# A change to a kernel

A Trainium2 kernel in raw Bass. Each change is traced through the code before it is run; then its result is given, and at the end why.

## The inputs

From the reference program:

~~~python
kernel_name = 'mk_conv_attn_hybrid_d2_conv_nhwc256_r2_b9772a'
~~~

The reference program's inputs, by name, type and shape:

~~~text
x: float32 [8, 32, 32, 128]
L0_conv_dw1: float32 [128]
L0_conv_pw1: float32 [128, 128]
L0_conv_b1: float32 [128]
L0_conv_dw2: float32 [128]
L0_conv_pw2: float32 [128, 128]
L0_conv_b2: float32 [128]
L0_conv_gamma: float32 [1]
L1_attn_W_in: float32 [584, 128]
L1_attn_conv_w: float32 [320, 4]
L1_attn_conv_b: float32 [320]
L1_attn_dt_bias: float32 [8]
L1_attn_A_log: float32 [8]
L1_attn_Dp: float32 [8]
L1_attn_gnorm_w: float32 [256]
L1_attn_norm_w: float32 [128]
L1_attn_W_out: float32 [128, 256]
L1_ffn_router_w: float32 [8, 128]
L1_ffn_w1: float32 [8, 341, 128]
L1_ffn_w2: float32 [8, 128, 341]
L1_ffn_w3: float32 [8, 341, 128]
~~~

## The kernel

This version passes the check below. Parts that the changes do not touch are left out, as marked.

~~~python
import concourse.bass as bass
from concourse import mybir
from contextlib import ExitStack
def conv_attn_ssm_moe(nc, x, xT, dw1, pw1, b1, dw2, pw2, b2, gamma, w_zdt, w_xbc, conv_w, conv_b,
                      dt_bias, a_log, d_skip, gnorm_w, norm_w, w_outT, routerT, w1T, w3T, w2T, out):
    fp32, bf16, f32r = mybir.dt.float32, mybir.dt.bfloat16, mybir.dt.float32r
    ALU, ACT, AX = mybir.AluOpType, mybir.ActivationFunctionType, mybir.AxisListType
    P = 128
    TILES = x.shape[0] // P
    NT = 8
    SEQ = NT * P
    C = x.shape[1]
    H, HD, NS = 8, 32, 32
    DI = H * HD
    TAPS = 4
    LAG = 6
    ATANH = [1.0, 0.33333157962211934, 0.20012429465084794, 0.1398064909942622, 0.14087686162896493]
    E, TOP = 8, 2
    HID = w1T.shape[2]
    HC = [(P * k, min(P, HID - P * k)) for k in range(-(-HID // P))]
    TOKENS = TILES * P
    SPLIT = 6
    PARTS = (SPLIT * NT, TILES - SPLIT * NT)
    REGION = [tiles * P + P for tiles in PARTS]
    FIRST_ROW = [0, E * REGION[0] + E * P]
    COUNT = [TOP * tiles + E for tiles in PARTS]
    FIRST_SLOT = [0, COUNT[0]]
    SLOTS = sum(COUNT)
    ROWS = FIRST_ROW[1] + E * REGION[1] + E * P
    ROW = C + 2
    GROUP = 4
    DIGITS = GROUP + 2
    PAD = TOP * TOKENS
    LN_EPS, RMS_EPS, FLT_EPS = 1e-5, 1e-5, 1.1920928955078125e-07
    ctx = ExitStack()
    with ctx:
        def sb(name, shape, dt=fp32):
            return ctx.enter_context(nc.sbuf_tensor(name, shape, dt))
        def ps(name, shape, dt=fp32):
            return ctx.enter_context(nc.psum_tensor(name, shape, dt))
        def sem(name):
            return ctx.enter_context(nc.semaphore(name))
# ... lines 43 to 47 left out
        HP = P // 2
        pickm = sb("pickm", [P, 16, HP], bf16)
        pick = sb("pick", [P, 16, P], bf16)
        mhalf = sb("mhalf", [P, 2])
# ... lines 52 to 60 left out
        XT, X = sb("XT", [P, SEQ]), sb("X", [P, NT, C])
        QH, QL = sb("QH", [P, 2, SEQ], f32r), sb("QL", [P, 2, SEQ], f32r)
        V = sb("V", [P, NT, C])
        PR, PT = sb("PR", [P, SEQ]), sb("PT", [P, SEQ])
        NM, RS, RG = sb("NM", [P, NT]), sb("RS", [P, NT]), sb("RG", [P, NT])
        TA = sb("TA", [P, NT, C])
        BN = sb("BN", [P, NT, 6])
        MV = sb("MV", [P, NT, 2])
        st = sb("st", [P, 2, 7, 4])
        XN = sb("XN", [P, 2, C])
        TR = sb("TR", [P, NT, C])
        XNT = sb("XNT", [P, 2 * P])
        XBC = sb("XBC", [P, 3, TAPS - 1 + SEQ])
        CV, TH = sb("CV", [P, 3, 2 * P]), sb("TH", [P, 3, 2 * P])
        SX = sb("SX", [P, 2, 3, 2 * P])
        CTP = sb("CTP", [P, 2, 2 * P])
        TZ = sb("TZ", [P, 2, DI])
        SZ = sb("SZ", [P, 3, 2, DI])
        dts = sb("dts", [P, 10, 2, H])
        DT = sb("DT", [P, 2, 2, H])
        CT = sb("CT", [P, 2, 2, H])
        ECUM, ETOT, DEC = (sb(n, [P, 2, 2, H]) for n in ("ECUM", "ETOT", "DEC"))
# ... lines 83 to 86 left out
        XDT = sb("XDT", [P, 2, DI + HD])
        XW, YO, Y2 = (sb(n, [P, DI]) for n in ("XW", "YO", "Y2"))
        YG = sb("YG", [P, DI])
        BNAT, GT = sb("BNAT", [P, P]), sb("GT", [P, P])
        ED, M = sb("ED", [P, H, P]), sb("M", [P, H, P])
        ST, STE = sb("ST", [P, DI]), sb("STE", [P, DI])
        SQ, SS = sb("SQ", [P, DI]), sb("SS", [P, 1])
        RY = sb("RY", [P, 2, 2])
        YT = sb("YT", [P, 2, P])
# ... lines 96 to 98 left out
        NMN = sb("NMN", [P, 2, NT])
        XA = sb("XA", [P, TOP, NT, ROW])
        rT = sb("rT", [P, E])
        XR, LR = (sb(n, [P, NT, E]) for n in ("XR", "LR"))
        RB = sb("RB", [P, E])
        LG, PB, SA = (sb(n, [P, NT, E]) for n in ("LG", "PB", "SA"))
        OHS = sb("OHS", [P, NT, E], bf16)
        PM = sb("PM", [P, TOP, NT, E])
        OH = sb("OH", [P, TOP, NT, E])
        M8 = sb("M8", [P, NT, 8])
        IX = sb("IX", [P, NT, 8], mybir.dt.uint32)
        IXF = sb("IXF", [P, NT, TOP])
        r8 = sb("r8", [P, 6, NT])
        OFF, OFFE = sb("OFF", [P, E]), sb("OFFE", [P, E])
        iota8, ebase = sb("iota8", [P, E]), sb("ebase", [P, 2, E])
        TOK = sb("TOK", [P, NT])
        SLF = sb("SLF", [P, TOP, NT])
        SL = sb("SL", [P, TOP, NT], mybir.dt.uint32)
        ZT = XA[:].rearrange("p a t c -> p (a t) c")
        ZI = sb("ZI", [P, 2, E], mybir.dt.uint32)
        pidx = sb("pidx", [P, 1])
        NTE, CTE = sb("NTE", [P, E]), sb("CTE", [P, E])
        NTI = sb("NTI", [P, E], mybir.dt.int32)
        itile = sb("itile", [P, SLOTS])
        GE = [a[:, 0:n * E].rearrange("p (t e) -> p t e", e=E) for a, n in zip((TA[:].rearrange("p t c -> p (t c)"), SX[:].rearrange("p a m t -> p (a m t)")), COUNT)]
        TB = sb("TB", [P, 3, SLOTS])
        EXPERT = sb("EXPERT", [P, SLOTS + DIGITS])
        DIGS = sb("DIGS", [P, SLOTS + 1])
        TBI = sb("TBI", [P, 2, SLOTS + 1], mybir.dt.int32)
        W1, W3 = sb("W1", [P, E * HID]), sb("W3", [P, E * HID])
        W2 = sb("W2", [P, E, len(HC), C])
        GX = sb("GX", [P, GROUP, ROW])
        GXT = TA[:, 0:2, :]
        HP3 = P * len(HC)
        SH = XT[:, 0:2 * HP3].rearrange("p (a h) -> p a h", a=2)
        WS = XBC[:].rearrange("p m t -> p (m t)")[:, 0:4 * HID].rearrange("p (a w h) -> p a w h", a=2, w=2)
        HT = V[:].rearrange("p t c -> p (t c)")[:, 0:2 * len(HC) * P].rearrange("p (a k t) -> p a k t", a=2, t=P)
        YE = sb("YE", [P, GROUP, C])
        DIX = sb("DIX", [P, GROUP, 1], mybir.dt.uint32)
        GATE = sb("GATE", [P, GROUP, 1])
        xg = nc.dram_tensor("rows_by_expert", [ROWS, ROW], fp32, kind="Internal").ap()
        zt = nc.dram_tensor("padding_rows", [E * P, ROW], fp32, kind="Internal").ap()
        yg = nc.dram_tensor("results_by_choice", [PAD + 2 * E * P, C], fp32, kind="Internal").ap()
        pX, pY = ps("pX", [P, 2 * 512]), ps("pY", [P, 2 * 512])
        pa, pb, pc, pd = (ps(n, [P, 512]) for n in ("pa", "pb", "pc", "pd"))
        S = {}
        wide = lambda a, k: a[:, k * SEQ:(k + 1) * SEQ]
        rows_ = XA[:].rearrange("p a t c -> p (a t c)")
        heads = lambda a: a[:].rearrange("p h t -> p (h t)")
        Y01 = [[PR[:], PT[:]], [heads(ED), heads(M)], [TR[:].rearrange("p t c -> p (t c)"), X[:].rearrange("p t c -> p (t c)")],
               [rows_[:, 0:SEQ], rows_[:, SEQ:2 * SEQ]]]
        Y01 = [[a.rearrange("p (t c) -> p t c", c=C) for a in two] for two in Y01]
        def s(name):
            if name not in S:
                S[name] = sem(name)
            return S[name]
        def upto(eng, name, base, c):
            if not isinstance(base, int):
                eng.wait_ge(s(name), base + c)
            elif base + c > 0:
                eng.wait_ge(s(name), min(base + c, TILES))
        def rows_written(c_, b):
            n = b // NT + 1
            return (s(f"scattered{c_}"), 16 * NT * n) if n <= SPLIT else (s(f"late{c_}"), 16 * NT * (n - SPLIT))
        def apart(eng):
            eng.sem_inc(s("apart"), 1)
        class Steps:
            def __init__(self, eng, name, base, c, tiles, per_tile):
                self.eng, self.sem, self.n = eng, s(name), 0
                self.start, self.total = base * per_tile + c * per_tile, tiles * per_tile
            def did(self, ins, last=False):
                self.n += 1
                assert self.n < self.total
                if last:
                    ins.then_inc(self.sem, self.total - self.n + 1)
                    self.n = self.total
                else:
                    ins.then_inc(self.sem, 1)
            def settle(self):
                self.eng.wait_ge(self.sem, self.start + self.n)
            def then(self, ins, last=False):
                self.did(ins, last)
                self.settle()
        def there(base, c):
            return not isinstance(base, int) or 0 <= base + c < TILES
        def experts_of(eng, t):
            packed = eng.value_load(TBI[0:1, 1, bass.ds(t, 1)], min_val=0, max_val=E ** DIGITS - 1)
            return [packed // E ** j % E for j in range(DIGITS)]
        block = ctx.enter_context(nc.Block())
        def batches(eng, step):
            for i in range(TILES + NT):
                step(i // NT * NT, i % NT)
        PIECES = {1: 0, 2: 1, 3: 2, 4: 3}
        LATE_ROWS = {g: (2 * (g - 5), 2 * (g - 5) + 1) for g in range(5, 5 + NT)}
        TABLE = {25: 0, 27: 1, 29: 2, 31: 3, 33: 4, 35: 5}
        LEAD, TURN = 13, FIRST_SLOT[1] // GROUP - 1
        GROUPS = SLOTS // GROUP
        ADDS = {TURN + 5 + b: b for b in range(SPLIT)}
        HALF = NT * C // 2
        def slot_groups(eng, group, between):
            for g in range(LEAD):
                group(g * GROUP)
                between(g)
            with eng.Fori(LEAD * GROUP, (TURN - 1) * GROUP + 1, GROUP) as t:
                group(t)
            for g in range(TURN, GROUPS):
                group(g * GROUP)
                between(g)
        NLOAD = 1 + 4 + 2 + 3 + 3 + 2 + 1 + 1
        @block.sync
        def _(sp):
            def load(dst, src):
                sp.dma_start(dst, src).then_inc(s("loaded"), 16)
# ... lines 212 to 235 left out
            def load_expert(dst, src):
                sp.dma_start(dst, src).then_inc(s("experts_loaded"), 16)
# ... lines 238 to 246 left out
            def load_xT(n):
                sp.wait_ge(s("v_ps"), n * NT)
                sp.dma_start(XT[:], xT[n * P:n * P + P, :]).then_inc(s("xT_loaded"), 16)
# ... lines 250 to 255 left out
            def fill_up(p_, experts):
                sp.wait_ge(s("zi_ready"), p_ + 1)
                for x_ in experts:
                    first = FIRST_ROW[p_] + x_ * REGION[p_]
                    row = sp.value_load(ZI[0:1, p_, x_:x_ + 1], min_val=first, max_val=first + REGION[p_] - P)
                    sp.dma_start(xg[bass.ds(row, P), :], zt[x_ * P:x_ * P + P, :]).then_inc(s("filled_up"), 16)
            def rows_complete(p_):
                sp.wait_ge(s("table_ready"), p_ + 1)
                for c_ in range(TOP):
                    sp.wait_ge(*rows_written(c_, (SPLIT - 1) * NT if p_ == 0 else TILES - NT))
                sp.wait_ge(s("filled_up"), 16 * E * (p_ + 1))
            def fetch(t, j):
                row = sp.value_load(TBI[0:1, 0, bass.ds(t + j, 1)], min_val=0, max_val=ROWS - P)
                if not (isinstance(t, int) and t == 0):
                    sp.wait_ge(s("gxt_ps"), t + j + 1 - GROUP)
                    sp.wait_ge(s("dix_ready"), t + j + 1 - GROUP)
                sp.dma_start(GX[:, j, :], xg[bass.ds(row, P), :]).then_inc(s(f"gx{j}_loaded"), 16)
            def fetches(t):
                for j in range(GROUP):
                    fetch(t, j)
            def results_written(slots):
                for j in range(GROUP):
                    sp.wait_ge(s(f"ye{j}_scattered"), 16 // GROUP * slots)
            def y_load(b, h):
                for c_ in range(TOP):
                    first = b * NT * P + h * NT // 2 * P + c_ * TOKENS
                    src = yg[first:first + NT // 2 * P, :].rearrange("(t p) c -> p t c", p=P)
                    sp.dma_start(Y01[b % len(Y01)][c_][:, h * NT // 2:(h + 1) * NT // 2, :], src).then_inc(s(f"y{b % len(Y01)}{h}_loaded"), 16)
# ... lines 284 to 314 left out
        def _(pe):
            mm = nc.tensor.matmul
            def project_q(halves):
                for h in halves:
                    mm(pX[:, 512 * h:512 * h + 512], pw1s[:], XT[:, 512 * h:512 * h + 512], start=True, stop=True).then_inc(s("q_ps"), NT // 2)
            def project_v():
                for j in range(NT):
                    last = mm(pX[:, P * j:P * j + P], XT[:, P * j:P * j + P], pw2s[:], start=True, stop=True)
                last.then_inc(s("v_ps"), NT)
            def step(base, i):
                o, k, e, d = i - 1, i - LAG, i - LAG - 1, i - 5
                fa, fb = i - 3, i - 4
# ... lines 327 to 330 left out
                if there(base, o):
# ... lines 332 to 335 left out
                    for j in range(NT):
                        last = nc.tensor.transpose(pY[:, P * j:P * j + P], PR[:, P * j:P * j + P], ident[:])
                    last.then_inc(s("pT_ps"), 1)
                if there(base, i):
                    upto(pe, "q_ready", base, NT)
# ... lines 341 to 360 left out
                if there(base, e):
# ... lines 362 to 370 left out
                    for m in range(2):
                        last = mm(y_heads[:, 4 * m:4 * m + 4, 0:HD], SX[:, (e // 2) % 2, m, P * (e % 2):P * (e % 2) + P], diagD[:, m, :], start=False, stop=True, skip_group_check=True)
                    last.then_inc(s("ydiag_ps"), 1)
                if there(base, k):
                    upto(pe, "bc_ready", base, k + 1)
                    upto(pe, "t_ready", base, o)
                    for m in range(3):
                        last = nc.tensor.transpose(pa[:, P * m:P * m + P], SX[:, par, m, tk], ident[:])
                    mm(pa[:, 3 * P:4 * P], SX[:, par, 2, tk], CTP[:, par, tk], start=True, stop=True, skip_group_check=True).then_inc(s("xs_ready"), 1)
                if there(base, k):
                    upto(pe, "ct3_ready", base, k + 1)
# ... lines 382 to 490 left out
            pe.wait_ge(s("consts"), 1)
            batches(pe, step)
            pe.wait_ge(s("experts_loaded"), 16 * 5)
            pe.wait_ge(s("table_ready"), 1)
            def x_T(t, j):
                j, t = j % GROUP, t + j // GROUP * GROUP
                pe.wait_ge(s(f"gx{j}_loaded"), t * 4 + 16)
                nc.tensor.transpose(pa[:, 0:P], GX[:, j, 0:C], ident[:]).then_inc(s("gxt_ps"), 1)
            def hidden(n, par, between):
                pe.wait_ge(s("gxt_ready"), n)
                pe.wait_ge(s("w1_ready"), n)
                for k, (h0, hn) in enumerate(HC):
                    last = mm(pX[0:hn, 512 * par + P * k:512 * par + P * k + P], WS[:, par, 0, h0:h0 + hn], GXT[:, par, :], start=True, stop=True, skip_group_check=True)
                last.then_inc(s("h1_ps"), 1)
                between()
                pe.wait_ge(s("w3_ready"), n)
                for k, (h0, hn) in enumerate(HC):
                    last = mm(pY[0:hn, 512 * par + P * k:512 * par + P * k + P], WS[:, par, 1, h0:h0 + hn], GXT[:, par, :], start=True, stop=True, skip_group_check=True)
                last.then_inc(s("h3_ps"), 1)
            def result(n, par, expert):
                pe.wait_ge(s("hh_ready"), n)
                if not isinstance(n, int) or n > 2:
                    pe.wait_ge(s("ye_ready"), n - 2)
                else:
                    pe.wait_ge(s("st_ready"), TILES)
                    pe.wait_ge(s("yo_ready"), TILES)
                    pe.wait_ge(s("t2_ready"), TILES)
                for k, (h0, hn) in enumerate(HC):
                    last = mm((pd, pb)[par][:, 0:C], HT[0:hn, par, k, :], W2[0:hn, bass.ds(expert, 1), k, :], start=k == 0, stop=k == len(HC) - 1)
                last.then_inc(s("y_ps"), 1)
            def group(t):
                experts = experts_of(pe, t)
                for j in range(GROUP):
                    def between():
                        if not (isinstance(t, int) and t + j == SLOTS - 1):
                            x_T(t, j + 1)
                    hidden(t + j + 1, j % 2, between)
                    if not (isinstance(t, int) and t + j == 0):
                        result(t + j, (j - 1) % 2, experts[j])
            def between(g):
                if g in PIECES:
                    step(TILES + NT, PIECES[g])
                if g == TURN - 1:
                    pe.wait_ge(s("table_ready"), 2)
            for name in ("gT_ready", "t_ready", "bnat_ready", "expD_ready", "nm_ready", "xdt_ready"):
                pe.wait_ge(s(name), TILES)
            x_T(0, 0)
            slot_groups(pe, group, between)
            result(SLOTS, 1, experts_of(pe, SLOTS)[0])
        @block.scalar
        def _(act):
            A = nc.scalar.activation
            for dst, src in ((pcol[:, 4:5], gamma.rearrange("(a n) -> a n", a=1).broadcast_to([P, 1])), (pcol[:, 0:1], dw1.rearrange("(p a) -> p a", a=1)), (pw1s[:], pw1), (pcol[:, 2:3], b1.rearrange("(p a) -> p a", a=1)),
                             (pcol[:, 1:2], dw2.rearrange("(p a) -> p a", a=1)), (pw2s[:], pw2)):
                act.dma_start(dst, src).then_inc(s("q_loaded"), 16)
            def take_q(base, halves):
                for h in halves:
                    q = slice(512 * h, 512 * h + 512)
                    act.wait_ge(s("q_ps"), base + NT // 2 + NT // 2 * h)
                    A(QH[:, base // NT % 2, q], pX[:, q], ACT.Identity, bias=pcol[:, 2:3]).then_inc(s("qh_ready"), NT // 2)
            def step(base, i):
                o, k, e, d = i - 1, i - LAG, i - LAG - 1, i - 5
                fa, fb = i - 3, i - 4
# ... lines 554 to 556 left out
                if there(base, o):
                    upto(act, "pT_ps", base, o + 1)
                    upto(act, "o_ps", base, o)
                    A(PT[:], pY[:], ACT.Copy).then_inc(s("pt_act"), 1)
# ... lines 561 to 564 left out
                if front_b:
                    for j in range(2):
                        upto(act, "z_ps", base, fb + j + 1)
                        upto(act, "sz_ready", base, fb)
                        A(TZ[:, j, :], (pb, pd)[j][:, 0:DI], ACT.Tanh).then_inc(s("tz_ready"), 1)
                if i == 7 and there(base, -NT):
                    upto(act, "rstd2_first", base, 0)
# ... lines 572 to 578 left out
                if front_a and base == 0:
                    upto(act, "norm_ready", base, fa + 2)
                    upto(act, "xnT_ps", base, fa)
                    for j in range(2):
                        last = A(XN[:, j, :], TA[:, fa % NT + j, :], ACT.Identity, bias=st[:, (fa // 2) % 2, 5, 2 + j:3 + j], scale=st[:, (fa // 2) % 2, 4, 2 + j:3 + j])
                    last.then_inc(s("xn_ready"), 2)
                if there(base, i):
                    upto(act, "nm_ready", base, i + 1)
                    upto(act, "pT_ps", base, i)
                    upto(act, "rg_ready", base, i - 1)
                    A(PR[:], pX[:], ACT.Exp, bias=NM[:, i:i + 1], accum_out=RS[:, i:i + 1]).then_inc(s("exp_ready"), 1)
                if i % 2 == 0 and there(base, k):
                    upto(act, "sx_ready", base, k + 2)
                    A(CTP[0:NS, kpar, :], SX[NS:2 * NS, kpar, 2, :], ACT.Copy).then_inc(s("bc_ready"), 2)
                if there(base, k):
                    upto(act, "xs_ready", base, k + 1)
# ... lines 595 to 611 left out
                if there(base, e):
                    upto(act, "yg_ready", base, e + 1)
                    upto(act, "sst_ready", base, e)
                    A(SQ[:], YG[:], ACT.Square, accum_out=SS[:]).then_inc(s("ss_ready"), 1)
                if there(base, k):
                    upto(act, "d_ps", base, k + 1)
# ... lines 618 to 630 left out
                if front_b:
                    upto(act, "t2_ready", base, fb - 6)
                    for j in range(2):
                        last = A(TR[:, fb % NT + j, :], TA[:, fb % NT + j, :], ACT.Identity, bias=st[:, (fb // 2) % 2, 5, j:j + 1], scale=st[:, (fb // 2) % 2, 6, j:j + 1])
                    last.then_inc(s("tr_ready"), 2)
                if i in (4, 6) and there(base, NT):
                    take_q(base + NT, [i // 6])
# ... lines 638 to 665 left out
            def normed(base, tiles):
                for j in tiles:
                    last = A(XA[:, 0, j, 0:C], T2[:, base + j, :], ACT.Identity, bias=rs2[:, 2, j:j + 1], scale=rs2[:, 1, j:j + 1])
                last.then_inc(s("xa_ready"), len(tiles))
# ... lines 670 to 672 left out
            act.wait_ge(s("masks"), 1)
            batches(act, step)
            def rows_T(n, par):
                act.wait_ge(s("gxt_ps"), n)
                A(GXT[:, par, :], pa[:, 0:P], ACT.Copy).then_inc(s("gxt_ready"), 1)
            def weights(par, expert):
                A(WS[:, par, 0, :], W1[:, bass.ds(expert * HID, HID)], ACT.Copy).then_inc(s("w1_ready"), 1)
            def silu(n, par):
                act.wait_ge(s("h1_ps"), n)
                A(SH[:, par, :], pX[:, 512 * par:512 * par + HP3], ACT.Silu).then_inc(s("silu_ready"), 1)
            def gate(t, j):
                n = t + j + 1
                act.wait_ge(s("y_ps"), n)
                act.wait_ge(s("dix_ready"), n)
                if not (isinstance(t, int) and t == 0):
                    act.wait_ge(s(f"ye{j}_scattered"), t * 4)
                A(YE[:, j, :], (pd, pb)[j % 2][:, 0:C], ACT.Copy, scale=GATE[:, j, 0:1]).then_inc(s("ye_ready"), 1)
            def group(t):
                experts = experts_of(act, t)
                for j in range(GROUP):
                    if not (isinstance(t, int) and t + j == SLOTS - 1):
                        weights((j + 1) % 2, experts[j + 2])
                        rows_T(t + j + 2, (j + 1) % 2)
                    silu(t + j + 1, j % 2)
                    if j >= 2:
                        gate(t, j - 2)
                    elif not (isinstance(t, int) and t == 0):
                        gate(t - GROUP, GROUP + j - 2)
            A(SQ[:, 0:1], SQ[:, 0:1], ACT.Silu)
            act.wait_ge(s("experts_loaded"), 16 * 5)
            act.wait_ge(s("table_ready"), 1)
            weights(0, experts_of(act, 0)[1])
            rows_T(1, 0)
            def store(b, h):
                tiles = slice(b * NT + h * NT // 2, b * NT + (h + 1) * NT // 2)
                act.dma_start(out.rearrange("(t p) c -> p t c", p=P)[:, tiles, :], T2[:, tiles, :]).then_inc(s("stored"), 16)
            def between(g):
                if g in PIECES:
                    step(TILES + NT, PIECES[g])
                if g == TURN - 1:
                    act.wait_ge(s("table_ready"), 2)
                if g - 1 in ADDS:
                    act.wait_ge(s("added"), 2 * ADDS[g - 1] + 2)
                    for h in range(2):
                        store(ADDS[g - 1], h)
            slot_groups(act, group, between)
            for j in (2, 1):
                gate(SLOTS - GROUP, GROUP - j)
            for b in range(GROUPS - TURN - 6, TILES // NT):
                for h in range(2):
                    act.wait_ge(s("added"), 2 * b + h + 1)
# ... lines 724 to 726 left out
        def _(pool):
# ... lines 728 to 731 left out
            for t, v in ((wx[:, DI + 2 * NS:], 0.0), (CTP[:], 0.0), (XBC[:, :, 0:TAPS - 1], 0.0), (CT3[:], 0.0),
                         (ST[:], 0.0), (XDT[:, :, DI:], 0.0), (ones[:], 1.0), (onesb[:], 1.0), (mhalf[:], -0.5)):
                g.memset(t, v)
            g.memset(tri[:], 1.0)
# ... lines 736 to 777 left out
            SPREAD = {(3, 3): (0, 1), (4, 2): (2, 3), (5, 2): (4, 5, 6, 7), (7, 2): (8, 9, 10), (0, 2): (11, 12), (1, 2): (13, 14, 15)}
            LATE = {(3, 3): (0, 1), (4, 2): (2, 3), (5, 2): (4, 5, 6, 7, 8), (6, 3): (9, 10, 11, 12), (7, 2): (13, 14, 15)}
            norming = {}
            def norm_for_experts(base, a, b):
# ... lines 782 to 796 left out
                last.then_inc(s("rstd2_ready" if b == NT else "rstd2_first"), NT)
            def step(base, i):
                o, k, e = i - 1, i - LAG, i - LAG - 1
                fn = i - 2
                par, half = (k // 2) % 2, k % 2
                b = base - (2 if i > 2 else 3) * NT
                def scatters(place):
                    if b >= 0 and (b < TILES - 2 * NT or i > 2) and b < TILES - NT:
                        for j in (SPREAD if b < TILES - 2 * NT else LATE).get((i, place), ()):
                            scatter_rows(b, j)
# ... lines 807 to 830 left out
                if there(base, e):
# ... lines 832 to 834 left out
                    g.tensor_scalar(RY[:, 0, 0:1], SS[:], 1.0 / DI, RMS_EPS, ALU.mult, ALU.add).then_inc(s("sst_ready"), 1)
                    upto(pool, "sst_ready", base, e + 1)
                    g.tensor_tensor(RY[:, 1, 0:1], RY[:, 0, 0:1], mhalf[:, 0:1], ALU.pow).then_inc(s("ry_ready"), 1)
                scatters(2)
                if i == 6 and there(base, -NT):
# ... lines 840 to 846 left out
                if i % 2 == 0 and there(base, fn):
                    mean, var = MV[:, fn % NT:fn % NT + 2, 0], MV[:, fn % NT:fn % NT + 2, 1]
                    upto(pool, "mv_ready", base, fn + 2)
                    steps = Steps(pool, "norm_steps", base, fn, 2, 2)
                    upto(pool, "tr_ready", base, fn)
                    apart(pool)
                    g.tensor_scalar(st[:, (fn // 2) % 2, 0, 0:2], var, 1.0, LN_EPS, ALU.mult, ALU.add)
                    g.tensor_scalar(NMN[:, (base + fn) // NT % 2, fn % NT:fn % NT + 2], mean, -1.0, 0.0, ALU.mult, ALU.add)
                    steps.then(g.tensor_scalar(st[:, (fn // 2) % 2, 0, 2:4], var, 1.0 + FLT_EPS, LN_EPS * FLT_EPS, ALU.mult, ALU.add))
                    steps.then(g.tensor_tensor(st[:, (fn // 2) % 2, 4, 0:4], st[:, (fn // 2) % 2, 0, 0:4], mhalf[:, 0:1].broadcast_to([P, 4]), ALU.pow), True)
                    apart(pool)
                    g.tensor_scalar(st[:, (fn // 2) % 2, 6, 0:2], st[:, (fn // 2) % 2, 4, 0:2], 1.0, 1.0, ALU.mult, ALU.add)
# ... lines 859 to 865 left out
            def bias_x(base, h):
                pool.wait_ge(s(f"x{h}_loaded"), 2 * base + 16)
                g.tensor_tensor(X[:, 4 * h:4 * h + 4, :], X[:, 4 * h:4 * h + 4, :], b2b[:, None, :].broadcast_to([P, 4, C]), ALU.add).then_inc(s("x_biased"), 4)
            def scatter_rows(b, j):
                g.indirect_dma_start(xg, bass.IndirectOffsetOnAxis(ap=SL[:, j // NT, j % NT:j % NT + 1], axis=0), XA[:, j // NT, j % NT, :], None).then_inc(rows_written(j // NT, b)[0], 16)
            pool.wait_ge(s("loaded"), 16 * NLOAD)
            pool.wait_ge(s("b2_scaled"), 1)
            bias_x(0, 0)
            bias_x(0, 1)
            batches(pool, step)
            def put(t, j):
                pool.wait_ge(s("ye_ready"), t + j + 1)
                apart(pool)
                g.indirect_dma_start(yg, bass.IndirectOffsetOnAxis(ap=DIX[:, j, :], axis=0), YE[:, j, :], None).then_inc(s(f"ye{j}_scattered"), 16)
            def group(t):
                for j in range(GROUP):
                    put(t, j)
            def between(g):
                if g in PIECES:
                    step(TILES + NT, PIECES[g])
                for j in LATE_ROWS.get(g, ()):
                    scatter_rows(TILES - NT, j)
            slot_groups(pool, group, between)
        @block.vector
        def _(dve):
            v = nc.vector
            tt, ts, stt = v.tensor_tensor, v.tensor_scalar, v.scalar_tensor_tensor
            def take_ql(base, halves):
                for h in halves:
                    q = slice(512 * h, 512 * h + 512)
                    dve.wait_ge(s("qh_ready"), base + NT // 2 + NT // 2 * h)
                    stt(QL[:, base // NT % 2, q], pX[:, q], pcol[:, 2:3], QH[:, base // NT % 2, q].bitcast(fp32), ALU.add, ALU.subtract).then_inc(s("q_ready"), NT // 2)
            bc = lambda a: a[:, :, None].broadcast_to([P, NT, E])
            routing = {}
            def logits(base):
                routing[base - NT] = Steps(dve, "route_steps", base, -NT, NT, 4)
                upto(dve, "rstd2_ready", base, 0)
                tt(LG[:], LR[:], bc(rs2[:, 1, :]), ALU.mult)
                routing[base - NT].did(tt(SA[:], bc(rs2[:, 3, :]), RB[:, None, :].broadcast_to([P, NT, E]), ALU.mult))
            def centred(b):
                routing[b].settle()
                routing[b].did(tt(LG[:], LG[:], SA[:], ALU.add))
            def logits_max(b):
                routing[b].settle()
                routing[b].did(v.tensor_reduce(r8[:, 0, :], LG[:], AX.X, ALU.max))
            def below(b):
                routing[b].settle()
                tt(LG[:], LG[:], bc(r8[:, 0, :]), ALU.subtract).then_inc(s("lsub_ready"), NT)
            def sums(b):
                upto(dve, "pexp_ready", b, NT)
                routing[b].did(v.tensor_reduce(r8[:, 1, :], PB[:], AX.X, ALU.add))
            def inverse_sums(b):
                routing[b].settle()
                routing[b].did(v.reciprocal(r8[:, 2, :], r8[:, 1, :]))
            def shares(b):
                routing[b].settle()
                routing[b].did(tt(PB[:], PB[:], bc(r8[:, 2, :]), ALU.mult))
            def best(b, js):
                routing[b].settle()
                apart(dve)
                for j in js:
                    last = v.max(M8[:, j, :], PB[:, j, :])
                routing[b].did(last)
            def best_index(b, js):
                routing[b].settle()
                apart(dve)
                for j in js:
                    last = v.max_index(IX[:, j, :], M8[:, j, :], PB[:, j, :])
                routing[b].did(last)
            def chosen(b):
                routing[b].settle()
                routing[b].did(v.tensor_copy(IXF[:], IX[:, :, 0:TOP]))
            def one_hots(b):
                routing[b].settle()
                for c_ in range(TOP):
                    last = tt(OH[:, c_], iota8[:, None, :].broadcast_to([P, NT, E]), bc(IXF[:, :, c_]), ALU.is_equal)
                routing[b].did(last)
            def both_hot(b):
                routing[b].settle()
                tt(OHS[:], OH[:, 0], OH[:, 1], ALU.add).then_inc(s("onehot_ready"), NT)
            def both_best(b):
                if b > 0:
                    dve.wait_ge(*rows_written(1, b - NT))
                v.tensor_copy(XA[:, 0, :, C + 1], TOK[:])
                ts(XA[:, 1, :, C + 1], TOK[:], float(TOKENS), None, ALU.add)
                routing[b].did(tt(r8[:, 3, :], M8[:, :, 0], M8[:, :, 1], ALU.add))
            def not_zero(b):
                routing[b].settle()
                routing[b].did(ts(r8[:, 4, :], r8[:, 3, :], 1e-9, None, ALU.add))
                ts(TOK[:], TOK[:], float(NT * P), None, ALU.add)
            def inverse(b):
                routing[b].settle()
                routing[b].did(v.reciprocal(r8[:, 5, :], r8[:, 4, :]))
            def gates(b):
                routing[b].settle()
                for c_ in range(TOP):
                    last = tt(XA[:, c_, :, C], M8[:, :, c_], r8[:, 5, :], ALU.mult)
                last.then_inc(s("xb_ready"), NT)
            def places(b):
                upto(dve, "places_ps", b, NT)
                bank = pb if b < TILES - NT else pc
                routing[b].did(tt(SA[:], bank[:, 2 * P + 2 * E:2 * P + 2 * E + NT * E].rearrange("p (a b) -> p a b", b=E), OFF[:, None, :].broadcast_to([P, NT, E]), ALU.add))
            def next_places(b):
                routing[b].settle()
                bank = pb if b < TILES - NT else pc
                tt(OFF[:], bank[:, 2 * P + 2 * E + NT * E:2 * P + 3 * E + NT * E], OFF[:], ALU.add)
            def keep_offsets():
                v.tensor_copy(OFFE[:], OFF[:]).then_inc(s("off_kept"), 1)
            def second_offsets():
                dve.wait_ge(s("off_kept"), 1)
                v.tensor_copy(OFF[:], ebase[:, 1])
            def rows(b):
                routing[b].settle()
                routing[b].then(tt(PM[:], OH[:], SA[:, None, :, :].broadcast_to([P, TOP, NT, E]), ALU.mult))
                routing[b].then(v.tensor_reduce(SLF[:], PM[:], AX.X, ALU.add), True)
                v.tensor_copy(SL[:], SLF[:]).then_inc(s("slots_ready"), NT)
            tables = {}
            def table_counts(p_):
                tables[p_] = Steps(dve, "table_steps", p_, 0, 1, 64)
                then, kept = tables[p_].then, (OFFE, OFF)[p_]
                if p_ == 1:
                    dve.wait_ge(s("route_steps"), 4 * TILES)
                    dve.wait_ge(s("slots_ready"), TILES)
                then(ts(NTE[:], kept[:], pidx[:, 0:1], 1.0, ALU.add, ALU.add))
                then(tt(CTE[:], kept[:], ebase[:, p_], ALU.subtract))
                v.tensor_copy(ZI[:, p_], NTE[:]).then_inc(s("zi_ready"), 1)
                dve.wait_ge(s("zi_ready"), p_ + 1)
                then(ts(NTE[:], CTE[:], 1.0 / P, (P - 1) / P - 63.5 / P, ALU.mult, ALU.add))
                then(v.tensor_copy(NTI[:], NTE[:]))
                then(v.tensor_copy(NTE[:], NTI[:]))
            def table_firsts(p_):
                then = tables[p_].then
                then(v.tensor_copy(CTE[:, 0:1], NTE[:, 0:1]))
                for x_ in range(1, E):
                    then(tt(CTE[:, x_:x_ + 1], CTE[:, x_ - 1:x_], NTE[:, x_:x_ + 1], ALU.add))
            def table_slots(p_):
                then, n = tables[p_].then, COUNT[p_]
                by = lambda a: a[:, None, :].broadcast_to([P, n, E])
                done, own = TB[:, 0, 0:n], itile[:, 0:n]
                upto(dve, "tr_ready", TILES, 0)
                upto(dve, "ydiag_ps", TILES, 0)
                then(tt(GE[p_][:], own[:, :, None].broadcast_to([P, n, E]), by(CTE), ALU.is_ge))
                then(v.tensor_reduce(done, GE[p_][:], AX.X, ALU.add))
            def table_tiles(p_):
                then, n = tables[p_].then, COUNT[p_]
                by = lambda a: a[:, None, :].broadcast_to([P, n, E])
                tile, own = TB[:, 1, 0:n], itile[:, 0:n]
                then(tt(GE[p_][:], GE[p_][:], by(NTE), ALU.mult))
                then(v.tensor_reduce(tile, GE[p_][:], AX.X, ALU.add))
                then(tt(tile, own, tile, ALU.subtract))
            def table_experts(p_):
                then, n, first = tables[p_].then, COUNT[p_], FIRST_SLOT[p_]
                done, tile, row = (TB[:, k, 0:n] for k in range(3))
                then(ts(tile, tile, float(P), float(FIRST_ROW[p_]), ALU.mult, ALU.add))
                then(stt(row, done, float(REGION[p_]), tile, ALU.mult, ALU.add))
                then(ts(EXPERT[:, 1 + first:1 + first + n], done, float(E - 1), None, ALU.min))
            def table_digits(p_):
                then, n, first = tables[p_].then, COUNT[p_], FIRST_SLOT[p_]
                row = TB[:, 2, 0:n]
                a, z = (0, TURN * GROUP) if p_ == 0 else (TURN * GROUP, SLOTS + 1)
                then(v.tensor_copy(DIGS[:, a:z], EXPERT[:, DIGITS - 1 + a:DIGITS - 1 + z]))
                for j in range(DIGITS - 2, -1, -1):
                    then(stt(DIGS[:, a:z], DIGS[:, a:z], float(E), EXPERT[:, j + a:j + z], ALU.mult, ALU.add))
                v.tensor_copy(TBI[:, 0, first:first + n], row)
                then(v.tensor_copy(TBI[:, 1, a:z], DIGS[:, a:z]), True)
                v.nop().then_inc(s("table_ready"), 1)
            def step(base, i):
# ... lines 1033 to 1041 left out
                CUM, TOT = CT[:, 0], CT[:, 1]
                def conv(tap, m):
                    fo = (d % NT) * P
                    return stt(CV[:, m, :], XBC[:, m, fo + tap:fo + tap + 256], cw[:, m, tap:tap + 1], CV[:, m, :], ALU.mult, ALU.add)
# ... lines 1046 to 1059 left out
                if i % 2 == 0 and there(base, k):
                    upto(dve, "th_ready", base, k + 2)
                    stt(SX[:, par].rearrange("p a b -> p (a b)"), TH[:].rearrange("p a b -> p (a b)"), 1.0, CV[:].rearrange("p a b -> p (a b)"), ALU.add, ALU.mult).then_inc(s("sx_ready"), 2)
                if front_b:
                    for j in range(2):
                        bank = (pb, pd)[j]
                        upto(dve, "tz_ready", base, fb + j + 1)
                        stt(SZ[:, fslot, j, :], TZ[:, j, :], 1.0, bank[:, 0:DI], ALU.add, ALU.mult).then_inc(s("sz_ready"), 1)
                        ts(XR[:, (fb + j) % NT, :], bank[:, DI + H:DI + H + E], st[:, fpar, 6, j:j + 1], st[:, fpar, 6, 2 + j:3 + j], ALU.mult, ALU.mult)
                        tt(dts[:, 0, j, :], bank[:, DI:DI + H], hrow[:, 0, :], ALU.add).then_inc(s("u_ready"), 1)
                if there(base, e):
                    upto(dve, "ydiag_ps", base, e + 1)
                    upto(dve, "yg_ready", base, e)
                    y_heads = pc[:].rearrange("p (h w) -> p h w", h=H)[:, :, 0:HD]
# ... lines 1074 to 1184 left out
                if there(base, o):
                    upto(dve, "rg_ready", base, o + 1)
                    upto(dve, "o_ps", base, o + 1)
                    if o % 4 == 0:
                        upto(dve, "x_biased", base, o + 4)
                    stt(TA[:, o % NT, :], pa[:, 0:C], RG[:, o % NT:o % NT + 1], X[:, o % NT, :], ALU.mult, ALU.add).then_inc(s("t_ready"), 1)
                if i == 2 and routes:
                    upto(dve, "out_ps", base, e + 1)
                    places(b)
                if there(base, e):
                    upto(dve, "out_ps", base, e + 1)
                    upto(dve, "ry_ready", base, e + 1)
                    upto(dve, "tr_ready", base, e + 1)
                    stt(LR[:, e % NT, :], pb[:, C:C + E], RY[:, 1, 0:1], XR[:, e % NT, :], ALU.mult, ALU.add)
                if i == 2 and routes:
# ... lines 1200 to 1205 left out
                if there(base, o):
                    upto(dve, "t_ready", base, o + 1)
                    v.bn_stats(BN[:, o % NT, :], TA[:, o % NT, :]).then_inc(s("bn_ready"), 1)
                if there(base, e):
                    upto(dve, "t2_ready", base, e + 1)
# ... lines 1211 to 1223 left out
                if base == 0 and i == 4:
                    dve.wait_ge(s("woT_ps"), 1)
                    v.tensor_copy(SQ[:], pd[:, 0:256]).then_inc(s("woT_ready"), 1)
                if i in (4, 6) and there(base, NT):
                    take_ql(base + NT, [i // 6])
# ... lines 1229 to 1238 left out
                if there(base, k):
                    if k % NT != 0:
                        upto(dve, "ste_ready", base, k + 1)
                        tt(ST[0:NS, :], STE[0:NS, :], pd[0:NS, DI:2 * DI], ALU.add).then_inc(s("st_ready"), 1)
                    else:
                        upto(dve, "state_ps", base, k + 1)
                        v.tensor_copy(ST[0:NS, :], pd[0:NS, DI:2 * DI]).then_inc(s("st_ready"), 1)
                        v.nop().then_inc(s("yo_ready"), 1)
                if base == (SPLIT + 1) * NT and i == 3:
                    keep_offsets()
                if base == (SPLIT + 1) * NT and i == 4:
                    second_offsets()
                if base == TILES and i == 4:
                    table_counts(0)
                    table_firsts(0)
                if base == TILES and i == 5:
                    table_slots(0)
                    table_tiles(0)
                if base == TILES and i == 6:
                    table_experts(0)
                    table_digits(0)
            dve.wait_ge(s("q_loaded"), 16 * 6)
            ts(pw1s[:], pw1s[:], pcol[:, 0:1], None, ALU.mult)
            ts(pw2s[:], pw2s[:], pcol[:, 1:2], pcol[:, 4:5], ALU.mult, ALU.mult).then_inc(s("q_setup"), 1)
            take_ql(0, [0, 1])
            dve.wait_ge(s("loaded"), 16 * NLOAD)
            dve.wait_ge(s("consts"), 1)
            dve.wait_ge(s("a_exp"), 1)
            ts(b2b[:], b2b[:], pcol[:, 4:5], None, ALU.mult).then_inc(s("b2_scaled"), 1)
            ts(hrow[:, 1, :], hrow[:, 1, :], -1.0, None, ALU.mult)
            ts(wz[:, 0:DI], wz[:, 0:DI], pcol[:, 3:4], 0.5, ALU.mult, ALU.mult)
# ... lines 1270 to 1280 left out
            dve.wait_ge(s("iotas"), 4)
            batches(dve, step)
            def gated(n, par):
                dve.wait_ge(s("silu_ready"), n)
                dve.wait_ge(s("h3_ps"), n)
                tt(HT[:, par].rearrange("p k t -> p (k t)"), SH[:, par, :], pY[:, 512 * par:512 * par + HP3], ALU.mult).then_inc(s("hh_ready"), 1)
            def weights(par, expert):
                v.tensor_copy(WS[:, par, 1, :], W3[:, bass.ds(expert * HID, HID)]).then_inc(s("w3_ready"), 1)
            def take_gates(t, j):
                dve.wait_ge(s(f"gx{j}_loaded"), t * 4 + 16)
                if not (isinstance(t, int) and t == 0):
                    dve.wait_ge(s(f"ye{j}_scattered"), t * 4)
                v.tensor_copy(DIX[:, j, :], GX[:, j, C + 1:C + 2])
                v.tensor_copy(GATE[:, j, :], GX[:, j, C:C + 1]).then_inc(s("dix_ready"), 1)
            def group(t):
                experts = experts_of(dve, t)
                for j in range(GROUP):
                    if not (isinstance(t, int) and t + j == SLOTS - 1):
                        weights((j + 1) % 2, experts[j + 2])
                    gated(t + j + 1, j % 2)
                    take_gates(t, j)
                    if isinstance(t, int) and t // GROUP in ADDS:
                        add(ADDS[t // GROUP], j)
                    if isinstance(t, int) and t + j in TABLE:
                        (table_counts, table_firsts, table_slots, table_tiles, table_experts, table_digits)[TABLE[t + j]](1)
            dve.wait_ge(s("experts_loaded"), 16 * 5)
            dve.wait_ge(s("table_ready"), 1)
            weights(0, experts_of(dve, 0)[1])
            def add(b, part):
                y0, y1 = (Y01[b % len(Y01)][c_].rearrange("p t c -> p (t c)") for c_ in range(TOP))
                t2 = T2[:, b * NT:b * NT + NT, :].rearrange("p t c -> p (t c)")
                h = part % 2
                cols = slice(h * HALF, h * HALF + HALF)
                if part < 2:
                    dve.wait_ge(s(f"y{b % len(Y01)}{h}_loaded"), 16 * TOP * (b // len(Y01) + 1))
                    tt(y0[:, cols], y0[:, cols], y1[:, cols], ALU.add).then_inc(s("y_added"), 1)
                else:
                    dve.wait_ge(s("y_added"), 2 * b + h + 1)
                    tt(t2[:, cols], t2[:, cols], y0[:, cols], ALU.add).then_inc(s("added"), 1)
            def between(g):
                if g in PIECES:
                    step(TILES + NT, PIECES[g])
                if g == TURN - 1:
                    dve.wait_ge(s("table_ready"), 2)
            slot_groups(dve, group, between)
            for b in range(SPLIT, TILES // NT):
                for h in range(2):
                    add(b, h)
                    add(b, h + 2)
def kernel(**inputs):
    import numpy as _np
    import concourse.bacc as _bacc
    from concourse import mybir as _mybir
    from concourse.bass_utils import run_bass_kernel_spmd as _run
# ... lines 1335 to 1358 left out
    for name, v in laid_out.items():
        v = _np.ascontiguousarray(v)
        arrays[f"in_{name}_dram"] = v
        args.append(nc.dram_tensor(f"in_{name}_dram", v.shape, _mybir.dt.from_np(v.dtype), kind="ExternalInput").ap())
    out = nc.dram_tensor("out_dram", (batch * height * width, chans), _mybir.dt.from_np(x.dtype), kind="ExternalOutput").ap()
# ... lines 1364 to 1367 left out
~~~

## The check

Each version is built for the chip and then run in the instruction-level simulator with its race detector on. The run must end, and the outputs must be finite and agree with the reference within bounds. A version can fail by a data race, a semaphore race, a deadlock, NaN or inf, wrong values, a read of memory that it has not written, or a refusal by the build. The simulator fills memory that was never written with NaN and refuses most reads of bytes that still belong to an earlier tile.

## Change 1, to the kernel above

~~~diff
--- before.py
+++ after.py
@@ -120,7 +120,7 @@
         NTE, CTE = sb("NTE", [P, E]), sb("CTE", [P, E])
         NTI = sb("NTI", [P, E], mybir.dt.int32)
         itile = sb("itile", [P, SLOTS])
-        GE = [a[:, 0:n * E].rearrange("p (t e) -> p t e", e=E) for a, n in zip((TA[:].rearrange("p t c -> p (t c)"), SX[:].rearrange("p a m t -> p (a m t)")), COUNT)]
+        GE = [a[:, 0:n * E].rearrange("p (t e) -> p t e", e=E) for a, n in zip((PR[:], SX[:].rearrange("p a m t -> p (a m t)")), COUNT)]
         TB = sb("TB", [P, 3, SLOTS])
         EXPERT = sb("EXPERT", [P, SLOTS + DIGITS])
         DIGS = sb("DIGS", [P, SLOTS + 1])
@@ -186,12 +186,12 @@
             return [packed // E ** j % E for j in range(DIGITS)]
         block = ctx.enter_context(nc.Block())
         def batches(eng, step):
-            for i in range(TILES + NT):
+            for i in range(TILES + NT - 1):
                 step(i // NT * NT, i % NT)
-        PIECES = {1: 0, 2: 1, 3: 2, 4: 3}
-        LATE_ROWS = {g: (2 * (g - 5), 2 * (g - 5) + 1) for g in range(5, 5 + NT)}
-        TABLE = {25: 0, 27: 1, 29: 2, 31: 3, 33: 4, 35: 5}
-        LEAD, TURN = 13, FIRST_SLOT[1] // GROUP - 1
+        PIECES = {1: (TILES, 7), 2: (TILES + NT, 0), 3: (TILES + NT, 1), 4: (TILES + NT, 2), 5: (TILES + NT, 3)}
+        LATE_ROWS = {g: (2 * (g - 6), 2 * (g - 6) + 1) for g in range(6, 6 + NT)}
+        TABLE = {29: 0, 31: 1, 33: 2, 35: 3, 37: 4, 39: 5}
+        LEAD, TURN = 14, FIRST_SLOT[1] // GROUP - 1
         GROUPS = SLOTS // GROUP
         ADDS = {TURN + 5 + b: b for b in range(SPLIT)}
         HALF = NT * C // 2
@@ -529,7 +529,7 @@
                         result(t + j, (j - 1) % 2, experts[j])
             def between(g):
                 if g in PIECES:
-                    step(TILES + NT, PIECES[g])
+                    step(*PIECES[g])
                 if g == TURN - 1:
                     pe.wait_ge(s("table_ready"), 2)
             for name in ("gT_ready", "t_ready", "bnat_ready", "expD_ready", "nm_ready", "xdt_ready"):
@@ -698,7 +698,7 @@
                         gate(t, j - 2)
                     elif not (isinstance(t, int) and t == 0):
                         gate(t - GROUP, GROUP + j - 2)
-            A(SQ[:, 0:1], SQ[:, 0:1], ACT.Silu)
+            A(TZ[:, 0, 0:1], mhalf[:, 0:1], ACT.Silu)
             act.wait_ge(s("experts_loaded"), 16 * 5)
             act.wait_ge(s("table_ready"), 1)
             weights(0, experts_of(act, 0)[1])
@@ -708,7 +708,7 @@
                 act.dma_start(out.rearrange("(t p) c -> p t c", p=P)[:, tiles, :], T2[:, tiles, :]).then_inc(s("stored"), 16)
             def between(g):
                 if g in PIECES:
-                    step(TILES + NT, PIECES[g])
+                    step(*PIECES[g])
                 if g == TURN - 1:
                     act.wait_ge(s("table_ready"), 2)
                 if g - 1 in ADDS:
@@ -881,10 +881,11 @@
                 for j in range(GROUP):
                     put(t, j)
             def between(g):
-                if g in PIECES:
-                    step(TILES + NT, PIECES[g])
+                if g in PIECES and g > 1:
+                    step(*PIECES[g])
                 for j in LATE_ROWS.get(g, ()):
                     scatter_rows(TILES - NT, j)
+            step(*PIECES[1])
             slot_groups(pool, group, between)
         @block.vector
         def _(dve):
@@ -1002,8 +1003,7 @@
                 then, n = tables[p_].then, COUNT[p_]
                 by = lambda a: a[:, None, :].broadcast_to([P, n, E])
                 done, own = TB[:, 0, 0:n], itile[:, 0:n]
-                upto(dve, "tr_ready", TILES, 0)
-                upto(dve, "ydiag_ps", TILES, 0)
+                upto(dve, ("pT_ps", "ydiag_ps")[p_], TILES, 0)
                 then(tt(GE[p_][:], own[:, :, None].broadcast_to([P, n, E]), by(CTE), ALU.is_ge))
                 then(v.tensor_reduce(done, GE[p_][:], AX.X, ALU.add))
             def table_tiles(p_):
@@ -1248,13 +1248,14 @@
                     keep_offsets()
                 if base == (SPLIT + 1) * NT and i == 4:
                     second_offsets()
-                if base == TILES and i == 4:
+                if base == TILES and i == 1:
                     table_counts(0)
                     table_firsts(0)
-                if base == TILES and i == 5:
+                if base == TILES and i == 2:
                     table_slots(0)
+                if base == TILES and i == 3:
                     table_tiles(0)
-                if base == TILES and i == 6:
+                if base == TILES and i == 4:
                     table_experts(0)
                     table_digits(0)
             dve.wait_ge(s("q_loaded"), 16 * 6)
@@ -1319,7 +1320,7 @@
                     tt(t2[:, cols], t2[:, cols], y0[:, cols], ALU.add).then_inc(s("added"), 1)
             def between(g):
                 if g in PIECES:
-                    step(TILES + NT, PIECES[g])
+                    step(*PIECES[g])
                 if g == TURN - 1:
                     dve.wait_ge(s("table_ready"), 2)
             slot_groups(dve, group, between)
~~~

### Trace

1. Hunks in order.
- `GE[0]` moves from `TA` to `PR`; `GE[1]` stays in `SX`.
- `batches` runs one step fewer.
- `PIECES` gains `(TILES, 7)` at g=1 and the other pieces move to g=2..5. `LATE_ROWS` starts at 6, `TABLE` covers 29..39, `LEAD` is 14.
- PE, ACT and DVE `between` call `step(*PIECES[g])`.
- The ACT warm-up Silu reads `mhalf` and writes `TZ`.
- Pool runs `step(*PIECES[1])` before its groups and skips it at g=1.
- `table_slots` waits on `pT_ps` (p=0) or `ydiag_ps` (p=1); `tr_ready` goes.
- The first table moves from (TILES, 4..6) to (TILES, 1..4).

2. Sizes. SPLIT=6 gives PARTS[0]=48, COUNT[0]=104 and TURN=25. `ADDS` keys are 30..35, and batches from `SPLIT` on are added after the groups. All six keys must therefore lie below GROUPS. COUNT[1]=2·(TILES-48)+8, so GROUPS=36 fits TILES=64, while TILES=56 gives GROUPS=32 and would lose additions in the passing version. TILES=64, SLOTS=144. `GE[0]` needs 104·8=832 columns and `PR` has 1024.

3. Is `OFFE` kept before `table_counts(0)` at (64,1)? `keep_offsets` runs when `base == (SPLIT + 1) * NT`, i.e. (56,3), five steps earlier on DVE, and `second_offsets` waits on `off_kept` at (56,4). The counts read `OFFE`, not `OFF`. With TILES=56 this would have failed; step 2 rules that size out.

4. Is `PR` free at (64,2)? Its printed writer is `A(PR[:], pX[:], ACT.Exp, ...)`, last for tile 63 at (56,7). Its printed readers are the PE transposes for `o`, last at (64,0), ending in `last.then_inc(s("pT_ps"), 1)`. The new wait asks for `pT_ps` ≥ min(64, 64), the final count. The Trainium skill's TensorE page states that matmuls complete in program order, so the increment on the last of eight transposes covers them all. The exponential precedes those transposes, which read its output, likely by a PE wait among the lines left out.

5. Who writes `PR` next? `Y01[0]` is `PR` and `PT`, filled by `y_load` on SP with results that need fetched slots. `rows_complete(0)` waits on `table_ready`, and DVE raises that after `table_tiles` has settled its last read of `GE[0]`. The `nop` increment follows the settled `then(..., True)`, so it does not run ahead of that work.

6. `table_ready` now comes at (64,4) rather than (64,6). Did any reuse lean on it coming later? `WS` lies in `XBC`. The printed DVE reader of `XBC` is `conv`, and tile 62's pair feeds `sx_ready` in (64,4) through `CV` and `th_ready`, before the table increment in the same DVE stream. ACT also waits for `sx_ready` 64 in its own (64,4). `GXT` lies in `TA`: `bn_stats` ends at (64,0) on DVE, and the ACT read into `TR` is at (64,2) on ACT itself. `pa`, `pb` and `pd` are guarded by PE waits on `t_ready`, `bnat_ready`, `xdt_ready`, `st_ready`, `yo_ready` and `t2_ready` at TILES, all untouched. The early signal exposes none of these.

7. Dropping `tr_ready`: for p=0 nothing of `TA` is written by the table any more. For p=1 `GE[1]` is in `SX`; `ydiag_ps` ≥ 64 follows every earlier PE read of `SX`, and ACT's `CTP` copy precedes the PE product that uses it. Closed by `upto(dve, ("pT_ps", "ydiag_ps")[p_], TILES, 0)`.

8. Silu. Without step (64,7) between them, the old line would read `SQ` right after `A(SQ[:], YG[:], ACT.Square ...)`; the new one reads `mhalf`, a [P,1] fp32 SBUF operand written by Pool's set-up memset. Was that write ordered before ACT? ACT waits on `norm_ready` at base 0, and the printed `pow` that makes those statistics reads `mhalf`. Does the write to `TZ` meet DVE's last read? ACT's last `sz_ready` wait only covers earlier tiles. But (64,6) has `upto(act, "yg_ready", base, e + 1)`, count 64. The name points to a product gated by `SZ`, whose producing line is left out; DVE reads `TZ` to make `SZ` four steps earlier, at (64,2). That order holds provided the unseen product reads `SZ` as its name suggests.

9. Deadlock with split step (64,7). At i=7, o=6, k=1 and e=0 all exceed TILES when added to 64, so those blocks are skipped. `there(64,-8)` remains, along with routing. DVE and ACT reach it after group(1). `take_gates(4, j)` waits for `ye{j}_scattered` ≥ 16, which is Pool's put of group 0. Pool runs (64,7) before that, so Pool must not wait there for another engine's (64,7). The printed Pool work at i=7 is `scatters(2)`, rows 13..15 of batch 48 under `LATE`. Their slots come from that batch's `rows(b)`, and `LATE` starts scattering at (64,3), so they belong to steps before 7. Other Pool lines of `step` are left out.

10. In the opposite direction, ACT at (64,7) waits for `rstd2_first`, and `rstd2_ready` for `logits` also comes from `norm_for_experts`; Pool's stream has passed (64,7) before any put. `both_best(56)` needs late1 ≥ 128, i.e. rows 8..15 of batch 48, which are issued before Pool's groups. Pool at g=1 would have needed ACT's group 2, because `put(t, 3)` waits `ye_ready` t+4; the front placement removes that knot.

11. Remaining pieces. (72,0..3) move to g=2..5 on every engine together, so their relative order is as before. `LATE_ROWS` g=6..13 gives j=0..15, and LEAD=14 reaches g=13, so all 16 scatters are issued. `TABLE` slots 29..39 fall in groups 7..9, unrolled, and `table_counts(1)` waits for `route_steps` 256 and `slots_ready` 64, made by (72,3) at g=5. Fori now runs t=56..96, and t=100 starts the unrolled tail.

12. `between(24)` is called by neither loop. Is the second table still seen before t=100? DVE writes it in group 9, before its later `hh_ready` and `dix_ready` increments. PE and ACT wait on those or on counts derived from them before group 25. SP waits on `table_ready` 2 in `rows_complete(1)`. Where SP calls `fill_up(1)` is left out; `zi_ready` 2 now comes in group 7 rather than 6, and the printed lines show no earlier need.

13. Forecast: a pass. The riskiest new access is the table's write of `PR` at (64,2), closed by the `pT_ps` wait at 64. The residual risk is a hang through unseen waits in Pool's (64,7) or SP's `fill_up(1)` placement.

Verdict before the run: it passes the check (chance of passing: 82 in 100).

### Result

The version passed the check. It also gave the right result on a Trainium2 chip.

## Why change 1 passed

A near version failed with a data race:

~~~text
RaceCondition: Single-core race (core 0)
READ(SQ) without proper synchronization with prior op WRITE(SQ) which is Activation instruction #1188, but this READ is only synchronized with Activation instructions through #1187.
Prior Instruction I-14383 : ACT Activation wait:S[sst_ready]>=63 out=[dt.float32@SQ_set:[[256, 128], [1, 256]], dt.float32@SS_set:[[1, 128], [1, 1]]] in=[dt.float32@YG_set:[[256, 128], [1, 256]], 0, 1, 0] func=ActivationFunctionType.Square  update:S[ss_ready]++1
Current Instruction I-14386 : ACT Activation out=[dt.float32@SQ_set:[[256, 128], [1, 1]]] in=[dt.float32@SQ_set:[[256, 128], [1, 1]], 0, 1, 0] func=ActivationFunctionType.Silu 
~~~

From that version to this one:

~~~diff
--- before.py
+++ after.py
@@ -699,5 +699,5 @@
                     elif not (isinstance(t, int) and t == 0):
                         gate(t - GROUP, GROUP + j - 2)
-            A(SQ[:, 0:1], SQ[:, 0:1], ACT.Silu)
+            A(TZ[:, 0, 0:1], mhalf[:, 0:1], ACT.Silu)
             act.wait_ge(s("experts_loaded"), 16 * 5)
             act.wait_ge(s("table_ready"), 1)
@@ -882,8 +882,9 @@
                     put(t, j)
             def between(g):
-                if g in PIECES:
+                if g in PIECES and g > 1:
                     step(*PIECES[g])
                 for j in LATE_ROWS.get(g, ()):
                     scatter_rows(TILES - NT, j)
+            step(*PIECES[1])
             slot_groups(pool, group, between)
         @block.vector
~~~

The place where the near version broke was the ACT boundary where `batches` now ends one step early. The last step there is (64,6), where `e` is -1, so `A(SQ[:], YG[:], ACT.Square, accum_out=SS[:])` runs for tile 63. The message shows exactly this: I-14383 waits `S[sst_ready]>=63`.

In the near version I-14386, the warm-up `A(SQ[:, 0:1], SQ[:, 0:1], ACT.Silu)`, follows and reads `SQ`. ACT is synchronised only through #1187, while the write is #1188. The rule comes from the message: a place later in the same engine's queue does not order a read after a write.

The first kernel had step (64,7) between them. Its `upto(act, "rstd2_first", base, 0)` waits for 64, and the Pool chain behind it likely starts from that Square's `ss_ready`; part of it is left out.

Here the Silu reads `mhalf` and writes `TZ`, so it takes nothing from the Square. The other differing hunk moves Pool's (64,7) ahead of its groups. It may guard against a wait cycle; the message shows none, and the printed lines do not close one.

`PR` as the table's scratch is kept safe by the `pT_ps` wait at 64.

The trace in hindsight. The forecast was right. Step 8 decided it: it saw that the old Silu "would read `SQ` right after" the Square, and the near run confirms this.

Step 3 is false in "five steps earlier": (56,3) to (64,1) is six steps; (56,4) is five. Step 9 is false in "all exceed TILES": 64+0 equals 64. The block is still skipped, because `there` needs a value below 64.

Step 8's `mhalf` order and its `TZ` order through `yg_ready`, the Pool side of steps 9 and 10, and the `fill_up(1)` placement in step 12 rested on left-out lines. The pass settles these for the simulated run. Whether the knot in step 10 is a real cycle, neither run shows.

To carry over. When a step is moved out from between two instructions of one engine, check which wait inside it ordered a later read after an earlier write, including reads by a dummy warm-up instruction.
